# A change to a kernel

A Trainium2 kernel in raw Bass for eight cores. Each change is traced through the code before it is run; then its result is given, and at the end why.

## The inputs

From the reference program:

~~~python
kernel_name = 'mk_hybrid_d1_jaxref_1024_02ed6e'
~~~

The reference program's inputs, by name, type and shape, before any split over the cores:

~~~text
L0_attn_a_x: float32 [16, 2048, 1024]
L0_attn_a_Wq: float32 [1024, 1024]
L0_attn_a_bq: float32 [1024]
L0_attn_a_Wk: float32 [1024, 1024]
L0_attn_a_bk: float32 [1024]
L0_attn_a_Wv: float32 [1024, 1024]
L0_attn_a_bv: float32 [1024]
L0_attn_a_Wo: float32 [1024, 1024]
L0_attn_b_Wq: float32 [1024, 1024]
L0_attn_b_Wk: float32 [1024, 1024]
L0_attn_b_Wv: float32 [1024, 1024]
L0_attn_b_Wo: float32 [1024, 1024]
L0_attn_b_bo: float32 [1024]
L0_ffn_Wp1: float32 [1024, 128]
L0_ffn_bp1: float32 [128]
L0_ffn_Wp2: float32 [128, 8]
L0_ffn_bp2: float32 [8]
L0_ffn_W1: float32 [8, 1024, 2048]
L0_ffn_b1: float32 [8, 2048]
L0_ffn_W2: float32 [8, 2048, 1024]
L0_ffn_b2: float32 [8, 1024]
L0_ffn_Wo: float32 [1024, 1024]
L0_ffn_bo: float32 [1024]
~~~

## The kernel

This version passes the check below. Parts that the changes do not touch are left out, as marked.

~~~python
import numpy as np
from contextlib import ExitStack
import concourse.bass as bass
import concourse.mybir as mybir
from concourse.bass_utils import run_bass_kernel_spmd
from concourse.bass_core_rust import IndirectOffsetOnAxis
F32 = mybir.dt.float32
BF16 = mybir.dt.bfloat16
I32 = mybir.dt.int32
ALU = mybir.AluOpType
AX = mybir.AxisListType
AF = mybir.ActivationFunctionType
B, S, D = 16, 2048, 1024
H, HD = 16, 64
NSEQ = 2
NT = S // 128
NG = S // 512
NCH = D // 128
FF = 2048
NFC = FF // 128
NEXP, NAV = 8, 128
INV_SCALE_A = 1.0 / 32.0
SCALE_B = float(64 ** -0.25)
EPS_LN = 1e-5
EPS_B = 1e-6
TWO_PI_HI = float(np.float32(2 * np.pi))
TWO_PI_LO = float(2 * np.pi - np.float64(np.float32(2 * np.pi)))
KB = 1024
SEMS = (
# ... lines 30 to 99 left out
    def __init__(self):
        self.at = {}
        self.n = {}
        self.known = False
    def again(self):
        self.n = {}
        self.known = True
    def N(self, sem, key=None, by=1):
        self.n[sem] = self.n.get(sem, 0) + by
        if key is not None:
            self.at[sem, key] = self.n[sem]
        return by
    def V(self, sem, key):
        return self.at[sem, key] if self.known else self.at.get((sem, key), 1)
    def last(self, sem):
        return self.n[sem]
def emit(nc, T):
    N, V, last = T.N, T.V, T.last
    es = ExitStack()
    xin = nc.dram_tensor("xin", [NSEQ, S, D], F32, kind="ExternalInput")
    yout = nc.dram_tensor("yout", [NSEQ, S, D], F32, kind="ExternalOutput")
    xs = nc.dram_tensor("xs", [NSEQ, S, D], F32, kind="Internal")
    wks = nc.dram_tensor("wks", [128, NCH, D], BF16, kind="Internal")
# ... lines 123 to 132 left out
    ]:
        dr[name] = nc.dram_tensor(name, shape, F32, kind="ExternalInput")
    sm = {name: es.enter_context(nc.semaphore(name)) for name in SEMS}
    place = [16512]
    def sb(name, shape, dt=F32):
        n = 4 if dt in (F32, I32) else 2
        for k in shape[1:]:
            n *= k
        t = nc.alloc_sbuf_tensor_at(name, shape, dt, offset=place[0])
        place[0] += (n + 31) // 32 * 32
        assert place[0] <= nc.sbuf_usable_end, name
        return t
# ... lines 145 to 161 left out
    def put(off, name, shape, dt=F32):
        place[0] = area + int(off * KB)
        return sb(name, shape, dt)
# ... lines 165 to 168 left out
    w_k = put(80, "a_wk", [128, NCH, D], BF16)
# ... lines 170 to 200 left out
    def layer(n, w1, w2, wo, h, xnT, rs, bo, xn, xt, more):
        f = Layer()
        f.w1 = [put(w1[i], f"w1s{n}{i}", [128, NCH, FF], BF16) for i in range(2)]
        f.w2 = [[put(o[i], f"w2s{n}{s}{i}", [128, 8, D], BF16) for i in range(2)]
                for s, o in enumerate((w2, (w1[0], w1[0] + 16)))]
        f.wo = put(wo, f"wof{n}", [128, NCH, D], BF16)
        f.h = put(h, f"h_sb{n}", [128, NFC, 512], BF16)
# ... lines 208 to 214 left out
    F_ = {1: layer(1, (0, 64), (136, 48), 32, 96, (152, 112), 120, 128, 132, 160, 192),
# ... lines 216 to 235 left out
    R_ = {(1, 0): router_place("a", 180, 184), (1, 1): router_place("f1", 200, 196),
# ... lines 237 to 248 left out
    kmin = sb("kmin", [128, D])
    qn_ = sb("qn_", [128, 2, D], BF16)
    ek = put(176, "ek", [128, D], BF16)
    kp = sb("kp", [128, 2, D], BF16)
    vb = sb("vb", [128, 2, D], BF16)
    qts = sb("qts", [128, 2, NCH, 128], BF16)
    cn = sb("cn", [128, 2, NCH, 128], BF16)
    af = sb("af", [128, 2, NCH, 128], BF16)
    bbo_bc = sb("bbo_bc", [128, D])
    mx16 = sb("mx16", [128, H])
    sm16 = sb("sm16", [128, H])
    kk = sb("kk", [128, 2, NCH])
    rk = sb("rk", [128, 2, NCH])
    def extra(j):
        return (j - 9) // 2 if j in (9, 11, 13, 15) else None
    def b_slot(k):
        return (k + 4) % 6
    wide = [es.enter_context(nc.psum_tensor(f"wide{i}", [128, 2, 512], F32)) for i in range(2)]
    bank = [es.enter_context(nc.psum_tensor(f"bank{i}", [128, 512], F32)) for i in range(4, 8)]
    half = [wide[0][:, 0, :], wide[0][:, 1, :], wide[1][:, 0, :], wide[1][:, 1, :]] + [b[:] for b in bank]
    def flip(i):
        return half[i].bitcast(BF16).rearrange("p (c t) -> p c t", c=NCH)
    def dsrc(n, s):
        return {"a": xin, "f": xs, "b": xs}[PH[n]][s]
    def ddst(n, s):
        return yout[s] if n == len(PH) - 1 else xs[s]
    def rows(ap, t):
        return ap[t * 128:(t + 1) * 128, :]
    PH = ("a", "f", "b", "f")
    def ln_buf(s, t):
        return t % 4 if s == 0 else 1 if t < 8 else 1 + t % 2
    def o_buf(s, t):
        return 0 if t < 12 else ((0, 2, 3, 0), (0, 1, 2, 3))[s][t - 12]
    def ln_sem(s, t):
        return "lnv" if s == 1 and t < 8 else "lna"
    def pool_init(g):
        g.memset(ident[:], 0.0).then_inc(sm["const"], N("const"))
        g.memset(psw[:], 0.0).then_inc(sm["const"], N("const"))
        g.memset(mask2[:], 1.0).then_inc(sm["const"], N("const"))
        g.memset(sels[:], 0.0).then_inc(sm["const"], N("const"))
        g.wait_ge(sm["const"], last("const"))
        g.affine_select(out=ident[:], in_=ident[:], compare_op=ALU.not_equal,
                        fill=1.0, base=0, pattern=[[-1, 128]], channel_multiplier=1)
        p3 = psw[:].rearrange("p (i two) -> p i two", two=2)
        g.affine_select(out=p3[:, :, 0], in_=p3[:, :, 0], compare_op=ALU.not_equal,
                        fill=-1.0, base=-1, pattern=[[-2, 64]], channel_multiplier=1)
        g.affine_select(out=p3[:, :, 1], in_=p3[:, :, 1], compare_op=ALU.not_equal,
                        fill=1.0, base=0, pattern=[[-2, 64]], channel_multiplier=1)
        g.affine_select(out=mask2[:, 0:1], in_=mask2[:, 0:1], compare_op=ALU.is_ge,
                        fill=0.0, base=63, pattern=[[0, 1]], channel_multiplier=-1)
        for b in range(NG):
            s4 = sels[:, b, :].rearrange("p (h i two) -> p h i two", h=2, two=2)
            g.affine_select(out=s4, in_=s4, compare_op=ALU.not_equal, fill=1.0, base=-32 * b,
                            pattern=[[0, 2], [-1, 32], [0, 2]], channel_multiplier=1)
        g.memset(v_sb[:, 6:, :, 64:128], 1.0)
        g.memset(one1[:], 1.0)
        g.memset(mhalf[:], -0.5)
        g.memset(lnk[:], float(-np.log(SCALE_B)))
        g.iota(pos[:], pattern=[[1, 512]], base=0, channel_multiplier=0, allow_small_or_imprecise_dtypes=True)
        g.iota(rev8[:], pattern=[[-1, NEXP]], base=NEXP, channel_multiplier=0,
               allow_small_or_imprecise_dtypes=True)
        ins = g.iota(grid[:], pattern=[[128, NFC]], base=0, channel_multiplier=1,
               allow_small_or_imprecise_dtypes=True)
        ins.then_inc(sm["const"], N("const"))
        for b in range(NG):
            g.wait_ge(sm["const"], last("const"))
            g.memset(poff[32 * b:32 * b + 32, :], float(512 * b)).then_inc(sm["const"], N("const"))
        g.wait_ge(sm["const"], last("const"))
        f3 = frow[:].rearrange("p (b i) -> p b i", b=NG)
        for i in range(32):
            ins = g.memset(f3[:, :, i], float(np.float32(10000.0 ** (-i / 32.0))))
        ins.then_inc(sm["const"], N("const", "all"))
    def place(key):
        return 8 + key[1] if key[0] == 3 and key[1] < 4 else key[-1] % 8
    def pool_rstd(g, key):
        i = place(key)
        g.wait_ge(sm["lns"], V("lns", key))
        g.tensor_scalar(rn[:, i, 0:1], mv[:, i, 1:2], EPS_LN, None, ALU.add).then_inc(sm["lnr"], N("lnr"))
        g.wait_ge(sm["lnr"], last("lnr"))
        g.tensor_tensor(rn[:, i, 0:1], rn[:, i, 0:1], mhalf[:, 0:1], ALU.pow).then_inc(sm["lnr"], N("lnr"))
        g.wait_ge(sm["lnr"], last("lnr"))
        g.tensor_scalar(rn[:, i, 1:2], mv[:, i, 0:1], rn[:, i, 0:1], -1.0, ALU.mult, ALU.mult
                        ).then_inc(sm["lnr"], N("lnr", key))
    def load_w(g, n, nm, dst, src):
        for hf in range(2):
            g.dma_start(dst[:, hf * 4:hf * 4 + 4, :],
                        src.rearrange("(c p) j -> p c j", p=128)[:, hf * 4:hf * 4 + 4, :]
                        ).then_inc(sm[f"{nm}{hf}"], N(f"{nm}{hf}", n, 16))
    def pool_attn_a(g, n):
        load_w(g, n, "wk", w_k, dr["aWkT"])
        load_w(g, n, "wv", w_v, dr["aWvT"])
        load_w(g, n, "wq", w_q, dr["aWqT"])
        load_w(g, n, "wo", w_o, dr["aWoT"])
        for s in range(NSEQ):
# ... lines 343 to 359 left out
            if s == 0:
                g.wait_ge(sm["wks"], V("wks", n))
            g.memset(v_sb[:, 0:6, :, 64:128], 1.0).then_inc(sm["ones"], N("ones", s))
            for c in range(NCH):
# ... lines 364 to 380 left out
    def pool_cos(g, sem, key, c, g_):
        g.wait_ge(sm[sem], V(sem, key))
        prev = before_chunk(key, 2)
        if prev:
            g.wait_ge(sm["rope"], V("rope", prev))
        g.tensor_tensor(rt1[:, c % 2, :], raw[:, c % 2, :], cos_t[:, g_ * 512:(g_ + 1) * 512], ALU.mult
                        ).then_inc(sm["pt1"], N("pt1", key))
    CHUNKS = [(s, k, g_, c) for s in range(NSEQ) for k, g_ in
              [("k", 0), ("k", 1), ("k", 2), ("k", 3), ("q", 0), ("q", 1), ("q", 2), ("q", 3)]
              for c in range(NCH)]
    def before_chunk(key, by):
        i = CHUNKS.index(key) - by
        return CHUNKS[i] if i >= 0 else None
    def gather_w1(g, n, s, cs):
        for c in cs:
            g.indirect_dma_start(F_[n].w1[s][:, c, :], None, dr["fW1"][:],
                                 IndirectOffsetOnAxis(idxw1[:, s, c:c + 1], 0)
                                 ).then_inc(sm[f"g1{c}"], N(f"g1{c}", (n, s), 16))
            if c == NCH - 1:
                g.indirect_dma_start(b1f[:, s, :], None, dr["fb1r"][:], IndirectOffsetOnAxis(idxb[:, s:s + 1], 0)
                                     ).then_inc(sm["gb1"], N("gb1", (n, s), 16))
    def gather_w2(g, n, s, cs):
        for c in cs:
            if c >= 8:
                g.wait_ge(sm[f"g2{c % 8}"], V(f"g2{c % 8}", (n, s, c - 8)))
            g.indirect_dma_start(F_[n].w2[s][c // 8][:, c % 8, :], None, dr["fW2"][:],
                                 IndirectOffsetOnAxis(idxw2[:, s, c:c + 1], 0)
                                 ).then_inc(sm[f"g2{c % 8}"], N(f"g2{c % 8}", (n, s, c), 16))
            if c == NFC - 1:
                g.indirect_dma_start(b2f[:, s, :], None, dr["fb2r"][:], IndirectOffsetOnAxis(idxb[:, s:s + 1], 0)
                                     ).then_inc(sm["gb2"], N("gb2", (n, s), 16))
    def pool_router_ones(g, n, s):
        g.wait_ge(sm["rl3"], V("rl3", (n, s)))
        g.memset(R_[n, s].ones[:], 1.0).then_inc(sm["rpl"], N("rpl", (n, s, "ones")))
    def pool_router(g, n, s):
        r = R_[n, s]
        g.wait_ge(sm["rdv"], V("rdv", (n, s, "var")))
        g.tensor_tensor(r.var[:], r.var[:], mhalf[:, 0:1], ALU.pow).then_inc(sm["rpl"], N("rpl", (n, s, "rstd")))
    def pool_ffn(g, n):
        f = F_[n]
        if n == 1:
            g.wait_ge(sm["pv"], V("pv", (1, NG * NCH * NT - 1)))
            gather_w2(g, n, 0, range(8, NFC))
            g.wait_ge(sm["om"], V("om", (0, 1, NT - 1, 1)))
        g.wait_ge(sm["bo3"], V("bo3", n))
        load_w(g, n, "wo", f.wo, dr["fWo"])
# ... lines 427 to 460 left out
    def pool_attn_b(g, n):
# ... lines 462 to 465 left out
        for j in range(nj):
            if j % NT == 0:
                if j > 0:
                    g.wait_ge(sm["om"], V("om", (n, j - 2, 1)))
                g.memset(af[:, j % 2, :, 0:64], 0.0).then_inc(sm["az"], N("az", (n, j)))
            g.wait_ge(sm["lna"], V("lna", (n, j)))
            if j == 0:
                g.wait_ge(sm["bo"], V("bo", n))
# ... lines 474 to 493 left out
            if 0 <= i < 4:
                gather_w1(g, 3, 0, range(2 * i, 2 * i + 2))
            elif 4 <= i < 8:
                gather_w2(g, 3, 0, range(2 * i - 8, 2 * i - 6))
            elif i == 8:
                g.wait_ge(sm["bq_"], V("bq_", (n, nj - 1, 1)))
                gather_w2(g, 3, 0, range(8, NFC))
    def pool_program(g):
        pool_init(g)
        pool_attn_a(g, 0)
        pool_ffn(g, 1)
        pool_attn_b(g, 2)
        pool_ffn(g, 3)
    stores = [0]
    def load_x(sy, n, key, sem, dst, s, t):
        sy.dma_start(dst, rows(dsrc(n, s), t)).then_inc(sm[sem], N(sem, key, 16))
    def store_x(sy, n, key, src, s, t):
        i = stores[0] % 4
        if stores[0] >= 4:
            sy.wait_ge(sm[f"sd{i}"], last(f"sd{i}"))
        T.at["slot", key] = i
        sy.dma_start(rows(ddst(n, s), t), src).then_inc(sm[f"sd{i}"], N(f"sd{i}", key, 16))
        stores[0] += 1
    def stored(sy, key):
        i = T.at.get(("slot", key), 0)
        sy.wait_ge(sm[f"sd{i}"], V(f"sd{i}", key))
    def all_stored(sy):
        for i in range(4):
            sy.wait_ge(sm[f"sd{i}"], last(f"sd{i}"))
    def load_kv(sy, s, t):
        b = ln_buf(s, t)
        load_x(sy, 0, (0, s, t), f"ld{b}", x_buf[b], s, t)
    def load_o(sy, s, t):
        b = o_buf(s, t)
        load_x(sy, 0, (0, "o", s, t), f"ld{b}", x_buf[b], s, t)
    def store_o(sy, s, t):
        sy.wait_ge(sm["res"], V("res", (0, s, t, 1)))
        store_x(sy, 0, (0, s, t), x_buf[o_buf(s, t)], s, t)
    def load_router(sy, n, s):
        r = R_[n, s]
        sy.dma_start(r.xl[:], xs[s, S - 1:S, :].rearrange("o (c p) -> p (o c)", p=128),
                     allow_slow_non_contiguous=True).then_inc(sm["xl"], N("xl", (n, s), 16))
        sy.dma_start(r.wp1[:], dr["fWp1"].rearrange("(c p) f -> p c f", p=128)
                     ).then_inc(sm["rl0"], N("rl0", (n, s), 16))
        sy.dma_start(r.bp1[:], dr["fbp1"][:]).then_inc(sm["rl1"], N("rl1", (n, s), 16))
        sy.dma_start(r.wp2[:], dr["fWp2"][:]).then_inc(sm["rl2"], N("rl2", (n, s), 16))
        sy.dma_start(r.bp2[:], dr["fbp2"][0:1, :].partition_broadcast(128)
                     ).then_inc(sm["rl3"], N("rl3", (n, s), 16))
    def sp_attn_a(sy, n):
        sy.dma_start(bq_c[:], dr["abq_fm"][:]).then_inc(sm["bq"], N("bq", n, 16))
        sy.dma_start(bk_c[:], dr["abk_fm"][:]).then_inc(sm["bk"], N("bk", n, 16))
        for t in range(NT):
            if t > 3:
                sy.wait_ge(sm["lna"], V("lna", (n, 0, t - 4)))
            load_kv(sy, 0, t)
            if t == 8:
                for hf in range(2):
                    sy.wait_ge(sm[f"wk{hf}"], V(f"wk{hf}", n))
                sy.dma_start(wks[:], w_k[:]).then_inc(sm["wks"], N("wks", n, 16))
        for s in range(NSEQ):
            for t in range(12):
                if t > 0:
                    stored(sy, (0, s, t - 1))
                elif s == 0:
                    sy.wait_ge(sm["lna"], V("lna", (n, 0, 12)))
                load_o(sy, s, t)
                for r in (2 * (t - 8), 2 * (t - 8) + 1):
                    if t >= 8 and s == 0:
                        if r > 0:
                            sy.wait_ge(sm["lnv"], V("lnv", (n, 1, r - 1)))
                        else:
                            sy.wait_ge(sm["lna"], V("lna", (n, 0, 13)))
                        load_kv(sy, 1, r)
                    elif t >= 8 and r < 4:
                        if r > 0:
                            sy.wait_ge(sm["lnv"], V("lnv", (1, r - 1)))
                        load_x(sy, 1, (1, "pre", r), "ldp", x_buf[1], 0, r)
                store_o(sy, s, t)
            if s == 0:
                sy.wait_ge(sm["wks"], V("wks", n))
                sy.wait_ge(sm["pv"], V("pv", (s, NG * NCH * NT - 1)))
                for hf in range(2):
                    sy.dma_start(w_k[:, hf * 4:hf * 4 + 4, :], wks[:, hf * 4:hf * 4 + 4, :]
                                 ).then_inc(sm[f"wr{hf}"], N(f"wr{hf}", n, 16))
                load_o(sy, s, 13)
                load_o(sy, s, 14)
                stored(sy, (0, s, 11))
                load_o(sy, s, 12)
                sy.wait_ge(sm["lnv"], V("lnv", (n, 1, 7)))
                load_kv(sy, 1, 8)
                store_o(sy, s, 12)
                stored(sy, (0, s, 12))
                load_o(sy, s, 15)
                store_o(sy, s, 13)
                stored(sy, (0, s, 13))
                load_kv(sy, 1, 9)
                for t in (14, 15):
                    store_o(sy, s, t)
                all_stored(sy)
                sy.wait_ge(sm["nrm"], V("nrm", (s, NG * NCH - 1)))
                load_router(sy, 1, 0)
                for t in range(10, NT):
                    sy.wait_ge(sm["lna"], V("lna", (n, 1, t - 2)))
                    load_kv(sy, 1, t)
                sy.wait_ge(sm["lna"], V("lna", (n, 1, NT - 2)))
            else:
                stored(sy, (0, s, 11))
                load_o(sy, s, 12)
                sy.wait_ge(sm["lnv"], V("lnv", (1, 3)))
                load_o(sy, s, 13)
                for k in range(4):
                    load_x(sy, 1, (1, k), f"ld{k + 4}", F_[1].xt[:, k, :], 0, k)
                sy.wait_ge(sm["pv"], V("pv", (s, NG * NCH * NT - 1)))
                load_o(sy, s, 14)
                load_o(sy, s, 15)
                for t in range(12, NT):
                    store_o(sy, s, t)
    def f_ld(k):
        return f"ld{(k + 4) % 8}"
    def sp_ffn(sy, n):
        f = F_[n]
        all_stored(sy)
        if n == 1:
            sy.wait_ge(sm["nrm"], V("nrm", (1, NG * NCH - 1)))
        else:
            sy.wait_ge(sm["lna"], V("lna", (2, NSEQ * NT - 1)))
        sy.dma_start(f.bo[:], dr["fbo"][0:1, :].partition_broadcast(128)).then_inc(sm["bo3"], N("bo3", n, 16))
        nk = NSEQ * NT
        for k in range(0 if n == 3 else 4, 8):
            load_x(sy, n, (n, k), f_ld(k), f.xt[:, k % 8, :], k // NT, k % NT)
        load_router(sy, n, 1)
        for k in range(nk):
            sy.wait_ge(sm["res"], V("res", (n, k, 1)))
            store_x(sy, n, (n, k), f.xt[:, k % 8, :], k // NT, k % NT)
            if k + 8 < nk:
                stored(sy, (n, k))
                load_x(sy, n, (n, k + 8), f_ld(k + 8), f.xt[:, k % 8, :], (k + 8) // NT, (k + 8) % NT)
            if k == nk - 5 and n == 1:
# ... lines 632 to 639 left out
    def load_b(sy, n, j):
        load_x(sy, n, (n, j), f"ld{b_slot(j)}", b_xt[:, b_slot(j), :], j // NT, j % NT)
    def sp_attn_b(sy, n):
        nk = NSEQ * NT
        for k in range(nk):
            sy.wait_ge(sm["res"], V("res", (n, k, 1)))
            store_x(sy, n, (n, k), b_xt[:, b_slot(k), :], k // NT, k % NT)
            if k + 6 < nk:
                stored(sy, (n, k))
                load_b(sy, n, k + 6)
            e = extra(k + 3)
            if e is not None:
                if e > 0:
                    sy.wait_ge(sm["lna"], V("lna", (3, e - 1)))
                stored(sy, (n, e))
                load_x(sy, 3, (3, "pre", e), "ldp", b_xe[:], 0, e)
            if k == NT:
                stored(sy, (n, NT - 1))
                load_router(sy, 3, 0)
    def sp_program(sy):
        sp_attn_a(sy, 0)
        sp_ffn(sy, 1)
        sp_attn_b(sy, 2)
        sp_ffn(sy, 3)
        all_stored(sy)
    def pe_flip(t, src, bk, sem, key):
        for c in range(NCH):
            ins = t.transpose(flip(bk)[:, c, :], src[:, c * 128:(c + 1) * 128], ident[:])
        ins.then_inc(sm[sem], N(sem, key))
    def slot_x(s, g_):
        return ring5[(3 * s + g_) % 5]
    def slot_q(s, g_):
        return ring5[(3 * s + 4 + g_) % 5]
    def pe_a_flip(t, n, s, tt):
        t.wait_ge(sm["lna"], V("lna", (n, s, tt)))
        if tt > 1 and ln_sem(s, tt - 2) == "lna":
            t.wait_ge(sm["tra"], V("tra", (n, s, tt - 2)))
        elif s > 0:
            t.wait_ge(sm["res"], V("res", (n, 0, NT - 1, tt % 2)))
            t.wait_ge(sm["trd"], V("trd", (n, s, 7)))
        pe_flip(t, a_xn[:], 6 + tt % 2, "tr", (n, s, tt))
    def pe_early_flip(t, sem_key):
        t.wait_ge(sm["lnv"], V("lnv", sem_key))
        pe_flip(t, a_xn[:], 6, "tr", sem_key)
    def pe_router(t, n, s, step, bk):
        r = R_[n, s]
        if step == 0:
            t.wait_ge(sm["xl"], V("xl", (n, s)))
            t.wait_ge(sm["rpl"], V("rpl", (n, s, "ones")))
            ins = t.matmul(half[bk][:, 0:8], r.ones[:], r.xl[:], start=True, stop=True)
        elif step == 1:
            t.wait_ge(sm["rdv"], V("rdv", (n, s, "sq")))
            ins = t.matmul(half[bk][:, 8:16], r.ones[:], r.xq[:], start=True, stop=True)
        elif step == 2:
            t.wait_ge(sm["rdv"], V("rdv", (n, s, "xl")))
            t.wait_ge(sm["rl0"], V("rl0", (n, s)))
# ... lines 696 to 703 left out
    def pe_chunk(t, n, s, kind, g_, c, w, wname):
        key = (s, kind, g_, c)
        prev = before_chunk(key, 2)
        if prev and prev[1:3] in (("k", 0), ("k", 1), ("k", 2), ("k", 3), ("q", 0)):
            t.wait_ge(sm["kev"], V("kev", prev))
        for cc in range(NCH):
            if c == 0 and cc % 4 == 0:
                t.wait_ge(sm[f"{wname}{cc // 4}"], V(f"{wname}{cc // 4}", n))
            ins = t.matmul(half[c % 2], w[:, cc, c * 128:(c + 1) * 128], slot_x(s, g_)[:, cc, :],
                           start=(cc == 0), stop=(cc == NCH - 1))
        ins.then_inc(sm["kmm"], N("kmm", key))
    def pe_swap(t, s, kind, g_, c):
        key = (s, kind, g_, c)
        t.wait_ge(sm["kev"], V("kev", key))
        prev = before_chunk(key, 2)
        if prev and prev[1:3] in (("k", 0), ("k", 1), ("k", 2), ("k", 3), ("q", 0)):
            t.wait_ge(sm["rope"], V("rope", (prev, "t2")))
        t.matmul(half[2 + c % 2], psw[:], raw[:, c % 2, :], start=True, stop=True
                 ).then_inc(sm["pmm"], N("pmm", key))
    def pe_tables(t):
        t.wait_ge(sm["tab"], V("tab", "cos"))
        t.wait_ge(sm["sin"], V("sin", "sin"))
        for i in range(2 * NG):
            if i > 1:
                t.wait_ge(sm["sin"], V("sin", i - 2))
            t.matmul(half[4 + i % 2], sels[:, i // 2, :], tcs[:, i % 2, :], start=True, stop=True
                     ).then_inc(sm["frq"], N("frq", i))
    def pe_out_mm(t, s, qg, u, cc, bk):
        tl, hf = u // 2, u % 2
        return t.matmul(half[bk], slot_q(s, qg)[:, cc, tl * 128:(tl + 1) * 128],
                        w_o[:, cc, hf * 512:(hf + 1) * 512], start=(cc == 0), stop=(cc == NCH - 1))
    def pe_last_out(t, n, s, u):
        if u == 0:
            t.wait_ge(sm["nrm"], V("nrm", (s, NG * NCH - 1)))
        else:
            uu = (NG - 1) * 8 + u - 2
            t.wait_ge(sm["res"], V("res", (n, s, uu // 2, uu % 2)))
        for cc in range(NCH):
            ins = pe_out_mm(t, s, NG - 1, u, cc, 6 + u % 2)
        ins.then_inc(sm["om"], N("om", (n, s, (NG - 1) * 4 + u // 2, u % 2)))
    def pe_v(t, n, s, i, after):
        g_, tl, hf = i // 8, i // 2 % 4, i % 2
        if after is not None:
            t.wait_ge(sm["vev"], V("vev", (s, after)))
        for cc in range(NCH):
            if s == 0 and i < 2 and cc % 4 == 0:
                t.wait_ge(sm[f"wv{cc // 4}"], V(f"wv{cc // 4}", n))
            ins = t.matmul(half[4 + hf], slot_x(s, g_)[:, cc, tl * 128:(tl + 1) * 128],
                           w_v[:, cc, hf * 512:(hf + 1) * 512], start=(cc == 0), stop=(cc == NCH - 1))
        ins.then_inc(sm["vmm"], N("vmm", (s, i)))
    def v_order(s):
        return list(range(NG * 8)) if s == 0 else [12, 13] + [i for i in range(NG * 8) if i not in (12, 13)]
    def pe_attn_a(t, n, s):
        vo = v_order(s)
        if s == 0:
            for tt in range(4):
                pe_a_flip(t, n, s, tt)
            pe_tables(t)
        else:
            for hh in range(2):
                t.wait_ge(sm["nev"], V("nev", (0, NG * NCH - 1, hh)))
                pe_v(t, n, s, vo[hh], None)
            pe_early_flip(t, (n, 1, 7))
            t.wait_ge(sm["trd"], V("trd", (n, 1, 7)))
            for u in range(8):
                pe_last_out(t, n, 0, u)
        for g_ in range(NG):
            if ln_sem(s, g_ * 4 + 3) == "lna":
                t.wait_ge(sm["tra"], V("tra", (n, s, g_ * 4 + 3)))
            for c in range(NCH):
                pe_chunk(t, n, s, "k", g_, c, w_k, "wr" if s else "wk")
                if (g_, c) != (0, 0):
                    pe_swap(t, *before_chunk((s, "k", g_, c), 1))
# ... lines 777 to 779 left out
                if s == 1 and (g_, c) in ((1, 3), (2, 0), (2, 5), (3, 4)):
                    if g_ == 1:
                        t.wait_ge(sm["vev"], V("vev", (s, 12)))
                    pe_router(t, 1, 0, ((1, 3), (2, 0), (2, 5), (3, 4)).index((g_, c)), 4)
        for j, i in enumerate(vo):
            if s == 1 and j < 2:
                continue
# ... lines 787 to 799 left out
        def place_of(i):
            return i // 128, i // 16 % 8, i % 16
        def scores(i):
            qg, hp, kc = place_of(i)
            if kc == 0 and qg > 0:
                t.wait_ge(sm["rope"], V("rope", (s, "q", qg, hp)))
            for hh in range(2):
                r = slice(hh * 64, hh * 64 + 64)
                ins = t.matmul(wide[i % 2][:, hh, :], k_sb[r, hp, kc * 128:(kc + 1) * 128],
                               slot_q(s, qg)[r, hp, :], start=True, stop=True)
            ins.then_inc(sm["st"], N("st", (s, i)))
        def values(i):
            qg, hp, kc = place_of(i)
            for hh in range(2):
                if kc == 0 and i > 0:
                    t.wait_ge(sm["nev"], V("nev", (s, i // 16 - 1, hh)))
                ins = t.matmul(half[4 + hh], v_sb[:, kc, hp, hh * 64:hh * 64 + 128], e_sb[:, i % 4, hh * 512:(hh + 1) * 512],
                               start=(kc == 0), stop=(kc == NT - 1))
            ins.then_inc(sm["pv"], N("pv", (s, i)))
        def between(i):
# ... lines 820 to 838 left out
            if kc >= 8 and qg > 0:
                cc = kc - 8
                if r == 0:
                    t.wait_ge(sm["nrm"], V("nrm", (s, (qg - 1) * 8 + cc)))
                    if cc == 0:
                        for hf in range(2):
                            t.wait_ge(sm[f"wo{hf}"], V(f"wo{hf}", n))
                if cc == 0 and not (qg == 1 and r == 0):
                    u = (qg - 1) * 8 + r - 1
                    t.wait_ge(sm["res"], V("res", (n, s, u // 2, u % 2)))
                ins = pe_out_mm(t, s, qg - 1, r, cc, 7)
                if kc == 15:
                    ins.then_inc(sm["om"], N("om", (n, s, (qg - 1) * 4 + r // 2, r % 2)))
        n_st = NG * NCH * NT
        scores(0)
# ... lines 854 to 864 left out
    def f_flip(t, n, k):
        t.wait_ge(sm["lna"], V("lna", (n, k)))
        if k > 5:
            t.wait_ge(sm["trd"], V("trd", (n, k - 2)))
        pe_flip(t, F_[n].xn[:, k % 2, :], 6 + k % 2, "tr", (n, k))
# ... lines 870 to 885 left out
    def pe_ffn(t, n, done):
        f = F_[n]
        for G in range(2 * NG):
# ... lines 889 to 893 left out
            for jc in range(NCH):
# ... lines 895 to 904 left out
                if G == 1 and jc % 2 == 0:
                    if jc == 0:
                        t.wait_ge(sm["res"], V("res", (n, 3, 0)))
                    pe_router(t, n, 1, jc // 2, 4)
                flips = (3, 4, 6, 7) if G == 0 else (1, 3, 5, 7)
                if jc in flips and G + 1 < 2 * NG:
                    if G == 0 and jc == 3:
                        t.wait_ge(sm["res"], V("res", (0, 1, NT - 1, 1) if n == 1 else (2, NSEQ * NT - 1, 1)))
                    f_flip(t, n, (G + 1) * 4 + flips.index(jc))
            if G == 2 * NG - 1 and n == 1:
                t.wait_ge(sm["trd"], V("trd", (n, 8 * NG - 2)))
                b_flip(t, 2, 0)
            for u in range(8):
                tl, hf = u // 2, u % 2
                k = G * 4 + tl
                if G > 0 or u > 1:
                    t.wait_ge(sm["res"], V("res", (n, k - 1, hf)))
                if G == 1 and u == 0:
                    t.wait_ge(sm["rdv"], V("rdv", (n, 1, "lg")))
                for jc in range(NCH):
# ... lines 925 to 928 left out
                    ins = t.matmul(half[4 + hf], f.rs[:, jc, tl * 128:(tl + 1) * 128],
                                   f.wo[:, jc, hf * 512:(hf + 1) * 512], start=(jc == 0), stop=(jc == NCH - 1))
                ins.then_inc(sm["om"], N("om", (n, k, hf)))
    def b_flip(t, n, j):
        t.wait_ge(sm["lna"], V("lna", (n, j)))
        if j > 1:
            t.wait_ge(sm["qte"], V("qte", (n, j - 2)))
        pe_flip(t, b_xn[:, j % 2, :], 6 if j == 0 else 5, "tr", (n, j))
    def pe_attn_b(t, n):
        nj = NSEQ * NT
        C = [wide[1][:, 0, :].rearrange("p (c e) -> p c e", c=4), wide[1][:, 1, :].rearrange("p (c e) -> p c e", c=4)]
        att8 = half[4].rearrange("p (c t) -> p c t", c=NCH)
        ks8 = half[4][:, 0:16].rearrange("p (c b) -> p c b", c=NCH)
        def proj(j, w, wname, b0, sem):
            for hf in range(2):
                for cc in range(NCH):
                    if j == 0 and cc % 4 == 0:
                        t.wait_ge(sm[f"{wname}{cc // 4}"], V(f"{wname}{cc // 4}", n))
                    ins = t.matmul(half[b0 + hf], b_xnT[:, j % 2, cc, :], w[:, cc, hf * 512:(hf + 1) * 512],
                                   start=(cc == 0), stop=(cc == NCH - 1))
                ins.then_inc(sm[sem], N(sem, (n, j, hf)))
# ... lines 950 to 980 left out
        for j in range(nj + 1):
# ... lines 982 to 997 left out
            if j < nj:
                if j > 1:
                    t.wait_ge(sm["res"], V("res", (n, j - 2, 1)))
                proj(j, x_k, "wk", 6, "bk_")
            else:
# ... lines 1003 to 1008 left out
            if e is not None:
                t.wait_ge(sm["lna"], V("lna", (3, e)))
                pe_flip(t, b_xne[:], 5, "tr", (3, e))
            if 0 <= step < 4:
# ... lines 1013 to 1024 left out
            if step == 2:
                t.wait_ge(sm["rac"], V("rac", (3, 0)))
            elif 0 <= step < 4:
                t.wait_ge(sm["rdv"], V("rdv", (3, 0, ("sum", "sum2", "", "lg")[step])))
            if j + 1 < nj:
# ... lines 1030 to 1033 left out
            if p >= 0:
# ... lines 1035 to 1039 left out
                for hf in range(2):
                    for c in range(NCH):
                        if p == 0 and c % 4 == 0:
                            t.wait_ge(sm[f"wo{c // 4}"], V(f"wo{c // 4}", n))
                        ins = t.matmul(half[6 + hf], af[:, p % 2, c, :], x_o[:, c, hf * 512:(hf + 1) * 512],
                                       start=(c == 0), stop=(c == NCH - 1))
                    ins.then_inc(sm["om"], N("om", (n, p, hf)))
    def pe_program(t):
        t.wait_ge(sm["const"], V("const", "all"))
        t.matmul(half[0][:, 0:1], frow[:], one1[0:1, :], start=True, stop=True).then_inc(sm["frq"], N("frq", "col"))
        for s in range(NSEQ):
            pe_attn_a(t, 0, s)
        pe_ffn(t, 1, 0)
        pe_attn_b(t, 2)
        pe_ffn(t, 3, 6)
    def dve_tables(v):
        def step(ins, key=None):
            ins.then_inc(sm["tab"], N("tab", key))
            v.wait_ge(sm["tab"], last("tab"))
# ... lines 1059 to 1075 left out
    def dve_stats(v, key, x, ld, ldkey):
        i = place(key)
        v.wait_ge(sm[ld], V(ld, ldkey))
        for h2 in range(2):
            ins = v.bn_stats(st6[:, i % 8, h2, :], x[:, h2 * 512:(h2 + 1) * 512])
        ins.then_inc(sm["lns"], N("lns"))
        v.wait_ge(sm["lns"], last("lns"))
        v.bn_aggr(mv[:, i, :], st6[:, i % 8, :, :]).then_inc(sm["lns"], N("lns", key))
    def dve_early(v, key, prev, ld, ldkey):
        dve_stats(v, key, x_buf[1], ld, ldkey)
        if prev:
            v.wait_ge(sm["tr"], V("tr", prev))
        v.wait_ge(sm["lnr"], V("lnr", key))
        i = place(key)
        v.tensor_scalar(a_xn[:], x_buf[1], rn[:, i, 0:1], rn[:, i, 1:2], ALU.mult, ALU.add
                        ).then_inc(sm["lnv"], N("lnv", key))
    def dve_early_out(v, key, dst):
        v.wait_ge(sm["tr"], V("tr", key))
        v.tensor_copy(dst, flip(6)).then_inc(sm["trd"], N("trd", key))
    def dve_kv_stats(v, s, t):
        b = ln_buf(s, t)
        dve_stats(v, (0, s, t), x_buf[b], f"ld{b}", (0, s, t))
    def dve_rotate(v, key, psem, bk, dst):
        s, kind, g_, c = key
        v.wait_ge(sm[psem], V(psem, key))
        v.tensor_tensor(rt2[:, c % 2, :], half[bk], sin_t[:, g_ * 512:(g_ + 1) * 512], ALU.mult
                        ).then_inc(sm["rope"], N("rope", (key, "t2")))
        v.wait_ge(sm["rope"], last("rope"))
        v.wait_ge(sm["pt1"], V("pt1", key))
        v.tensor_tensor(dst, rt1[:, c % 2, :], rt2[:, c % 2, :], ALU.add).then_inc(sm["rope"], N("rope", key))
    def dve_last_out(v, s, u):
        dve_residual(v, s, (NG - 1) * 8 + u, 6 + u % 2)
    def dve_residual(v, s, u, bk):
        tt, hf = u // 2, u % 2
        b = o_buf(s, tt)
        if hf == 0:
            v.wait_ge(sm[f"ld{b}"], V(f"ld{b}", (0, "o", s, tt)))
        v.wait_ge(sm["om"], V("om", (0, s, tt, hf)))
        x = x_buf[b][:, hf * 512:(hf + 1) * 512]
        v.tensor_tensor(x, x, half[bk], ALU.add).then_inc(sm["res"], N("res", (0, s, tt, hf)))
    def dve_v(v, n, s, i):
        tt, hf = i // 2, i % 2
        v.wait_ge(sm["vmm"], V("vmm", (s, i)))
        v.tensor_tensor(v_sb[:, tt, hf * 4:hf * 4 + 4, :].rearrange("p c (b d) -> p c b d", b=3)[:, :, 0:3:2, :],
                        half[4 + hf].rearrange("p (c b d) -> p c b d", c=4, b=2),
                        bv_bc[:, hf * 512:(hf + 1) * 512].rearrange("p (c b d) -> p c b d", c=4, b=2),
                        ALU.add).then_inc(sm["vev"], N("vev", (s, i)))
    def dve_attn_a(v, n, s):
        vo = v_order(s)
        if s == 0:
            for tt in range(4):
                dve_kv_stats(v, s, tt)
            dve_tables(v)
        else:
            dve_early_out(v, (n, 1, 7), slot_x(1, 1)[:, :, 3 * 128:4 * 128])
            v.wait_ge(sm["bv"], V("bv", (n, s)))
            for i in vo[:2]:
                dve_v(v, n, s, i)
            for u in range(8):
                dve_last_out(v, 0, u)
        for g_ in range(NG):
            sl = slice(g_ * 512, (g_ + 1) * 512)
# ... lines 1138 to 1146 left out
        if s == 0:
            v.wait_ge(sm["bv"], V("bv", (n, s)))
            v.wait_ge(sm["wks"], V("wks", n))
        for i in vo[2 * s:]:
            dve_v(v, n, s, i)
        for c in range(NCH):
            dve_rotate(v, (s, "q", 0, c), "pmm", 2 + c % 2, slot_q(s, 0)[:, c, :])
        def evict(i):
            v.wait_ge(sm["pv"], V("pv", (s, i * 16 + 15)))
            if i > 0:
                v.wait_ge(sm["nrm"], V("nrm", (s, i - 1)))
            for hh in range(2):
                v.tensor_copy(pv_x[:, hh, :], half[4 + hh]).then_inc(sm["nev"], N("nev", (s, i, hh)))
        def normalize(i):
            dst = slot_q(s, i // 8)[:, i % 8, :]
            v.wait_ge(sm["nev"], last("nev"))
            v.tensor_copy(pv_s[0:64, :], pv_x[64:128, 0, :])
            v.tensor_copy(pv_s[64:128, :], pv_x[0:64, 1, :]).then_inc(sm["nrm"], N("nrm"))
            v.wait_ge(sm["nrm"], last("nrm"))
            v.reciprocal(pv_s[:], pv_s[:]).then_inc(sm["nrm"], N("nrm"))
            v.wait_ge(sm["nrm"], last("nrm"))
            for hh in range(2):
                r = slice(hh * 64, hh * 64 + 64)
                ins = v.tensor_tensor(dst[r, :], pv_x[r, hh, :], pv_s[r, :], ALU.mult)
            ins.then_inc(sm["nrm"], N("nrm", (s, i)))
        for i in range(NG * NCH + 1):
            qg, r = i // 8, i % 8
            if i > 0:
                evict(i - 1)
                if (i - 1) // 8 > 0:
                    dve_residual(v, s, i - 1 - 8, 7)
                early = r - 1 if qg == NG - 1 and r > 0 and (s == 0 or r < 5) else None
                if early is not None:
# ... lines 1180 to 1183 left out
            if qg == NG - 1 and s == 0:
                dve_early(v, (n, 1, r), (n, 1, r - 1) if r > 0 else (n, 0, NT - 1), "ld1", (n, 1, r))
            elif qg == NG - 1 and r < 4:
                dve_early(v, (1, r), (1, r - 1) if r > 0 else (n, 1, NT - 1), "ldp", (1, "pre", r))
            if qg + 1 < NG:
# ... lines 1189 to 1197 left out
    def dve_router(v, n, s, part, bk):
        r = R_[n, s]
        def step(ins, key=None):
            ins.then_inc(sm["rdv"], N("rdv", key and (n, s, key)))
            v.wait_ge(sm["rdv"], last("rdv"))
        if part != 2:
            v.wait_ge(sm["rpe"], V("rpe", (n, s, part)))
        if part == 0:
# ... lines 1206 to 1208 left out
            step(v.tensor_mul(r.xq[:], r.xl[:], r.xl[:]), "sq")
        elif part == 1:
            step(v.reduce_sum(r.var[:], half[bk][:, 8:16], axis=AX.X), "sum2")
            step(v.tensor_scalar(r.var[:], r.var[:], 1.0 / D, EPS_LN, ALU.mult, ALU.add), "var")
# ... lines 1213 to 1231 left out
    def dve_ffn(v, n):
        f = F_[n]
        def flip_out(k):
            v.wait_ge(sm["tr"], V("tr", (n, k)))
            v.tensor_copy(f.xnT[k // 4 % 2][:, :, k % 4 * 128:(k % 4 + 1) * 128], flip(6 + k % 2)
                          ).then_inc(sm["trd"], N("trd", (n, k)))
# ... lines 1238 to 1242 left out
        for G in range(2 * NG):
            for tl in range(4):
# ... lines 1245 to 1247 left out
                if G > 0:
                    v.wait_ge(sm["lna"], V("lna", (n, k)))
                else:
                    v.wait_ge(sm[f_ld(k)], V(f_ld(k), (n, k)))
# ... lines 1252 to 1266 left out
            for u in range(8):
                k, hf = G * 4 + u // 2, u % 2
                x = f.xt[:, k % 8, hf * 512:(hf + 1) * 512]
                v.wait_ge(sm["padd"], V("padd", (n, k)))
                v.wait_ge(sm["om"], V("om", (n, k, hf)))
                v.scalar_tensor_tensor(x, half[4 + hf], 0.3, x, ALU.mult, ALU.add
                                       ).then_inc(sm["res"], N("res", (n, k, hf)))
    def dve_attn_b(v, n):
        nj = NSEQ * NT
# ... lines 1276 to 1279 left out
        def residual(j):
            v.wait_ge(sm["padd"], V("padd", (n, j)))
            for hf in range(2):
                x = b_xt[:, b_slot(j), hf * 512:(hf + 1) * 512]
                v.wait_ge(sm["om"], V("om", (n, j, hf)))
                v.tensor_tensor(x, x, half[6 + hf], ALU.add).then_inc(sm["res"], N("res", (n, j, hf)))
        stored(v, (1, nj - 8))
        stored(v, (1, nj - 6))
# ... lines 1288 to 1340 left out
    def dve_program(v):
        for s in range(NSEQ):
            dve_attn_a(v, 0, s)
        dve_ffn(v, 1)
        dve_attn_b(v, 2)
        dve_ffn(v, 3)
    def act_tables(a):
        a.wait_ge(sm["tab"], V("tab", "ang"))
        a.activation(tsh[:], ang[:], AF.Sin, scale=0.5).then_inc(sm["sin"], N("sin", "half"))
        a.activation(tcs[:, 1, :], ang[:], AF.Sin).then_inc(sm["sin"], N("sin", "sin"))
        for i in range(2 * NG):
            b, dst = i // 2, (cos_t, sin_t)[i % 2]
            a.wait_ge(sm["frq"], V("frq", i))
            a.copy(dst[:, b * 512:(b + 1) * 512], half[4 + i % 2]).then_inc(sm["sin"], N("sin", i))
    def act_ln(a, key, x, dst):
        i = place(key)
        a.wait_ge(sm["lnr"], V("lnr", key))
        a.activation(dst, x, AF.Identity, bias=rn[:, i, 1:2], scale=rn[:, i, 0:1]
                     ).then_inc(sm["lna"], N("lna", key))
    def act_router(a, n, s, bk):
        r = R_[n, s]
        a.wait_ge(sm["rpe"], V("rpe", (n, s, 2)))
        a.wait_ge(sm["rl1"], V("rl1", (n, s)))
        a.activation(r.gate[:], half[bk][:, 16:17], AF.Gelu, bias=r.bp1[:]).then_inc(sm["rac"], N("rac", (n, s)))
    def act_attn_a(a, n, s):
        def tile(tt):
            if tt > 0:
                a.wait_ge(sm["tr"], V("tr", (n, s, tt - 1)))
            act_ln(a, (n, s, tt), x_buf[ln_buf(s, tt)], a_xn[:])
        def flip_out(tt):
            a.wait_ge(sm["tr"], V("tr", (n, s, tt)))
            a.copy(slot_x(s, tt // 4)[:, :, tt % 4 * 128:(tt % 4 + 1) * 128], flip(6 + tt % 2)
                   ).then_inc(sm["tra"], N("tra", (n, s, tt)))
        def chunk(kind, g_, c, bias):
            key = (s, kind, g_, c)
            a.wait_ge(sm["kmm"], V("kmm", key))
            prev = before_chunk(key, 2)
            if prev:
                psem = "pmm" if prev[1] == "k" or prev[2] == 0 else "qpm"
                a.wait_ge(sm[psem], V(psem, prev))
                a.wait_ge(sm["pt1"], V("pt1", prev))
            a.activation(raw[:, c % 2, :], half[c % 2], AF.Identity, bias=bias[:, c:c + 1]
                         ).then_inc(sm["kev"], N("kev", key))
# ... lines 1384 to 1411 left out
    def act_hidden(a, n, G, fc):
        s = G // NG
        a.wait_ge(sm["hm"], V("hm", (n, G, fc)))
        a.activation(F_[n].h[:, fc, :], half[fc % 2], AF.Gelu, bias=b1f[:, s, fc:fc + 1]
                     ).then_inc(sm["hev"], N("hev", (n, G, fc)))
    def act_ffn(a, n, done):
        f = F_[n]
        def tile(k):
            if k > 5:
                a.wait_ge(sm["tr"], V("tr", (n, k - 2)))
            act_ln(a, (n, k), f.xt[:, k % 8, :], f.xn[:, k % 2, :])
        for G in range(2 * NG):
# ... lines 1424 to 1434 left out
            if G > 0:
                a.wait_ge(sm["om"], V("om", (n, G * 4 - 1, 1)))
            for jc in range(NCH):
                a.wait_ge(sm["rm"], V("rm", (n, G, jc)))
# ... lines 1439 to 1453 left out
    def act_b_ln(a, n, j):
        if j > 1:
            a.wait_ge(sm["tr"], V("tr", (n, j - 2)))
        act_ln(a, (n, j), b_xt[:, b_slot(j), :], b_xn[:, j % 2, :])
    def act_attn_b(a, n):
        nj = NSEQ * NT
        att8 = half[4].rearrange("p (c t) -> p c t", c=NCH)
        def flip_out(j):
            a.wait_ge(sm["tr"], V("tr", (n, j)))
            if j > 1:
                a.wait_ge(sm["bv_"], V("bv_", (n, j - 2, 1)))
            a.copy(b_xnT[:, j % 2, :, :], flip(6 if j == 0 else 5)).then_inc(sm["tra"], N("tra", (n, j)))
# ... lines 1466 to 1478 left out
        def attention_out(j, b):
            if j % NT * 2 + b == 0:
                return
            a.wait_ge(sm["att"], V("att", (n, j, b)))
            if j > 1:
                a.wait_ge(sm["om"], V("om", (n, j - 2, 1)))
            a.copy(af[:, j % 2, :, b * 64:(b + 1) * 64], att8).then_inc(sm["aev"], N("aev", (n, j, b)))
        flip_out(0)
# ... lines 1487 to 1540 left out
    def act_program(a):
        for s in range(NSEQ):
            act_attn_a(a, 0, s)
        act_ffn(a, 1, 0)
        act_attn_b(a, 2)
        act_ffn(a, 3, 6)
    with nc.Block() as block:
        @block.tensor
        def _(e):
            pe_program(e)
        @block.vector
        def _(e):
            dve_program(e)
        @block.scalar
        def _(e):
            act_program(e)
        @block.gpsimd
        def _(e):
            pool_program(e)
        @block.sync
        def _(e):
            sp_program(e)
    es.close()
    return nc
def build_program():
    table = Table()
    emit(bass.Bass("TRN2", target_bir_lowering=False), table)
    table.again()
    return emit(bass.Bass("TRN2", target_bir_lowering=False), table)
def make_inputs(core, nseq, **w):
    def T(a):
        return np.ascontiguousarray(a.T)
# ... lines 1573 to 1591 left out
def kernel(**inputs):
    inputs = {k: np.asarray(v, dtype=np.float32) for k, v in inputs.items()}
    ncores = 8
    nc = build_program()
    in_maps = [make_inputs(core, NSEQ, **inputs) for core in range(ncores)]
    res = run_bass_kernel_spmd(nc, in_maps, core_ids=list(range(ncores)))
    out = np.empty((B, S, D), dtype=np.float32)
    for core in range(ncores):
        out[core * NSEQ:(core + 1) * NSEQ] = np.asarray(res.results[core]["yout"]).reshape(NSEQ, S, D)
    return out
~~~

## The check

Each version is built for the chip and then run in the instruction-level simulator with its race detector on. The run must end, and the outputs must be finite and agree with the reference within bounds. A version can fail by a data race, a semaphore race, a deadlock, NaN or inf, wrong values, a read of memory that it has not written, or a refusal by the build. The simulator fills memory that was never written with NaN and refuses most reads of bytes that still belong to an earlier tile.

## Change 1, to the kernel above

~~~diff
--- before.py
+++ after.py
@@ -276,9 +276,10 @@
         return ap[t * 128:(t + 1) * 128, :]
     PH = ("a", "f", "b", "f")
     def ln_buf(s, t):
-        return t % 4 if s == 0 else 1 if t < 8 else 1 + t % 2
+        return t % 4 if s == 0 else 1 if t < 8 else (2, 0, 1)[(t - 8) % 3]
     def o_buf(s, t):
-        return 0 if t < 12 else ((0, 2, 3, 0), (0, 1, 2, 3))[s][t - 12]
+        return 0 if t < 12 else ((0, 2, 3, 1), (0, 1, 2, 3))[s][t - 12]
+    LAST = ((13, 14, 12, 15), (12, 13, 14, 15))
     def ln_sem(s, t):
         return "lnv" if s == 1 and t < 8 else "lna"
     def pool_init(g):
@@ -570,32 +571,30 @@
                         load_x(sy, 1, (1, "pre", r), "ldp", x_buf[1], 0, r)
                 store_o(sy, s, t)
             if s == 0:
-                sy.wait_ge(sm["wks"], V("wks", n))
+                sy.wait_ge(sm["lnv"], V("lnv", (n, 1, 7)))
+                load_o(sy, s, 15)
                 sy.wait_ge(sm["pv"], V("pv", (s, NG * NCH * NT - 1)))
-                for hf in range(2):
-                    sy.dma_start(w_k[:, hf * 4:hf * 4 + 4, :], wks[:, hf * 4:hf * 4 + 4, :]
-                                 ).then_inc(sm[f"wr{hf}"], N(f"wr{hf}", n, 16))
                 load_o(sy, s, 13)
                 load_o(sy, s, 14)
                 stored(sy, (0, s, 11))
                 load_o(sy, s, 12)
-                sy.wait_ge(sm["lnv"], V("lnv", (n, 1, 7)))
-                load_kv(sy, 1, 8)
-                store_o(sy, s, 12)
-                stored(sy, (0, s, 12))
-                load_o(sy, s, 15)
-                store_o(sy, s, 13)
-                stored(sy, (0, s, 13))
-                load_kv(sy, 1, 9)
-                for t in (14, 15):
+                sy.wait_ge(sm["wks"], V("wks", n))
+                for hf in range(2):
+                    sy.dma_start(w_k[:, hf * 4:hf * 4 + 4, :], wks[:, hf * 4:hf * 4 + 4, :]
+                                 ).then_inc(sm[f"wr{hf}"], N(f"wr{hf}", n, 16))
+                for i, t in enumerate(LAST[s]):
                     store_o(sy, s, t)
+                    if i in (1, 3):
+                        stored(sy, (0, s, LAST[s][i - 1]))
+                        load_kv(sy, 1, 8 + i // 2)
                 all_stored(sy)
+                load_kv(sy, 1, 10)
                 sy.wait_ge(sm["nrm"], V("nrm", (s, NG * NCH - 1)))
                 load_router(sy, 1, 0)
-                for t in range(10, NT):
-                    sy.wait_ge(sm["lna"], V("lna", (n, 1, t - 2)))
+                for t in range(11, NT):
+                    sy.wait_ge(sm["lna"], V("lna", (n, 1, t - 3)))
                     load_kv(sy, 1, t)
-                sy.wait_ge(sm["lna"], V("lna", (n, 1, NT - 2)))
+                sy.wait_ge(sm["lna"], V("lna", (n, 1, NT - 1)))
             else:
                 stored(sy, (0, s, 11))
                 load_o(sy, s, 12)
@@ -733,14 +732,16 @@
         return t.matmul(half[bk], slot_q(s, qg)[:, cc, tl * 128:(tl + 1) * 128],
                         w_o[:, cc, hf * 512:(hf + 1) * 512], start=(cc == 0), stop=(cc == NCH - 1))
     def pe_last_out(t, n, s, u):
+        tt = LAST[s][u // 2]
         if u == 0:
             t.wait_ge(sm["nrm"], V("nrm", (s, NG * NCH - 1)))
+        elif u == 1:
+            t.wait_ge(sm["res"], V("res", (n, s, (NG - 1) * 4 - 1, 1)))
         else:
-            uu = (NG - 1) * 8 + u - 2
-            t.wait_ge(sm["res"], V("res", (n, s, uu // 2, uu % 2)))
+            t.wait_ge(sm["res"], V("res", (n, s, LAST[s][u // 2 - 1], u % 2)))
         for cc in range(NCH):
-            ins = pe_out_mm(t, s, NG - 1, u, cc, 6 + u % 2)
-        ins.then_inc(sm["om"], N("om", (n, s, (NG - 1) * 4 + u // 2, u % 2)))
+            ins = pe_out_mm(t, s, NG - 1, tt % 4 * 2 + u % 2, cc, 6 + u % 2)
+        ins.then_inc(sm["om"], N("om", (n, s, tt, u % 2)))
     def pe_v(t, n, s, i, after):
         g_, tl, hf = i // 8, i // 2 % 4, i % 2
         if after is not None:
@@ -1104,7 +1105,7 @@
         v.wait_ge(sm["pt1"], V("pt1", key))
         v.tensor_tensor(dst, rt1[:, c % 2, :], rt2[:, c % 2, :], ALU.add).then_inc(sm["rope"], N("rope", key))
     def dve_last_out(v, s, u):
-        dve_residual(v, s, (NG - 1) * 8 + u, 6 + u % 2)
+        dve_residual(v, s, LAST[s][u // 2] * 2 + u % 2, 6 + u % 2)
     def dve_residual(v, s, u, bk):
         tt, hf = u // 2, u % 2
         b = o_buf(s, tt)
~~~

### Trace

1. The hunks, in order.
 - `ln_buf`: tiles (1, 8..15) of the K/V pass move from buffers 1, 2, 1, 2... to 2, 0, 1, 2, 0, 1, 2, 0.
 - `o_buf`: tile (0, 15) moves from x_buf[0] to x_buf[1]. `LAST` gives the order of the last four output tiles: 13, 14, 12, 15 for s = 0, and 12..15 for s = 1.
 - `sp_attn_a`, s = 0 tail: the order of loads, stores and the `w_k` restore, the load of (1, 10), the waits `t - 3`, and the final `NT - 1`. Semaphores ld0 to ld3, sd0 to sd3, wr0, wr1.
 - `pe_last_out`: tile order, `res` waits and `om` keys. Banks 6 and 7.
 - `dve_last_out`: same order on VectorE.

2. x_buf[1] and load_o(0, 15). The last early tile (1, 7) is read by `dve_early`: bn_stats, then the tensor_scalar that increments `lnv` (n, 1, 7). SP now waits exactly that, then issues the load. Could SP be waiting for an lnv that itself needs SP? Tile (1, 7) is loaded at t = 11, r = 7, before `store_o(sy, 0, 11)`. The store waits res (0, 0, 11, 1), made by VectorE at i = 32 (u = 23), while lnv 7 is made at i = 31. The wait is already satisfied. ld1 sees (1, 7), then o15; the first had landed, since lnv depends on it, so no increment of o15 can serve the wait for (1, 7).

3. x_buf[2], x_buf[3] and x_buf[0] for 13, 14, 12. 13 and 14 load after the wait for the last `pv` of s = 0. Their former readers under the names `x_buf[2]` and `x_buf[3]` are LN tiles (0, 14) and (0, 15), finished before any attention. 12 goes to x_buf[0] after `stored(sy, (0, s, 11))`. The buffers of the four tiles are 2, 3, 0, 1, all distinct, so no output load waits on another tile of this group.

4. Stores, by hand. Twelve stores precede, so 13 takes sd0, 14 sd1, 12 sd2, 15 sd3.
 - i = 0: store 13.
 - i = 1: store 14, `stored` 13, load_kv(1, 8) into `ln_buf(1,8)` = 2, the buffer of 13.
 - i = 2: store 12.
 - i = 3: store 15, `stored` LAST[0][2] = 12, load_kv(1, 9) into buffer 0, the buffer of 12.
 - `all_stored`, then load_kv(1, 10) into buffer 1, the buffer of 15.
 Each load follows the full completion of the store that reads the same bytes. Per the Trainium skill's page on DMA, only the full increment proves that the data has landed. Each sd has one store in flight, because `store_x` waits `last` of its slot.

5. Loop 11..15. t = 11 waits lna (1, 8), buffer 2, held by 8. t = 12 waits lna 9, buffer 0. t = 13 waits 10, buffer 1. t = 14 waits 11, buffer 2. t = 15 waits 12, buffer 0. The lna increment comes from the activation that reads the buffer. It depends on lnr, which depends on the statistics, so both readers are done. Each ld has one load in flight.

6. Entry to s = 1. The t = 0 trip has no wait of its own and writes x_buf[0]. That buffer holds (1, 15), so the old wait for `NT - 2` would be too weak. The new wait is `V("lna", (n, 1, NT - 1))`, which closes it. The pre loads into x_buf[1] have no wait at r = 0; that buffer last held (1, 13), whose lna is earlier on the same ScalarE queue. load_o(1, 13) into buffer 1 follows lnv (1, 3). load_o(1, 14) into buffer 2 and load_o(1, 15) into buffer 3 follow the s = 1 pv wait.
 Could lna (1, 15) need something SP issues later? PE needs the router tensors at chunks (1,3)..(3,4). `load_router(sy, 1, 0)` is issued before the loop. wr0 and wr1 are issued earlier still. The output loads after this point feed only attention residuals.

7. Does the delayed load_kv(1, 8) make a cycle? It now waits res 13 and, through store 14, res 14. On VectorE the s = 1 branch is printed: early_out, two dve_v, eight `dve_last_out`, and only then the g_ loop. Statistics of tile 8 lie in the omitted lines of that loop or later; the s = 0 tail after `early` has omitted lines too, which cannot be read here. PE likewise does all eight `pe_last_out` before its chunk loop. Those need nrm, res, om and the loads of output tiles 13, 14, 12 and 15 only, none of them tile 8. Within the printed code no cycle appears.

8. `pe_last_out`, s = 0.
 - u = 0: tt = 13, bank 6, column index 13 % 4 * 2 = 2, so tl = 1 and hf = 0. Bank 6 was released by the wait for trd (n, 1, 7).
 - u = 1: bank 7 was last drained by residual u = 23, which is (11, 1); the wait is (NG-1)*4-1 = 11, half 1. Agrees.
 - u = 2: tt = 14, waits res (13, 0), bank 6. u = 4: tt = 12, waits res (14, 0). u = 7: tt = 15, waits res (12, 1), bank 7.
 VectorE: residual index 26, 27, 28, 29, 24, 25, 30, 31; the om keys (0, 0, tt, hf) match PE's order, and the bank is 6 + u % 2 on both sides. The ld wait at hf = 0 names ld2, ld3, ld0, ld1, matching the loads.
 For s = 1 the formula gives 12 + (u - 2)//2, as before, so calls from omitted lines see the same waits.

9. Other users of reordered keys. `pe_a_flip` at tt = 8, 9 waits res (n, 0, NT - 1, tt % 2). Tile 15 is still last, so banks 6 and 7 are drained. Semaphore values come from the key table, so SP's waits for res 13, 14, 12, 15 rise in the order of VectorE's increments. The DRAM rows use t, so placement in xs is unchanged; the router reads row S-1 after all_stored.

10. The `w_k` restore. It is still after the pv wait and has the wks wait just before it. The readers wait wr0 and wr1 at c = 0. It sits behind `stored` 11 and load 12, neither of which needs w_k. Closed.

11. Does x_buf[0] share bytes with something live while it holds (1, 9..15)? The placement lines are left out. The earlier version let load_o(1, 0) write it once lna (1, 14) was reached, while the late router steps and chunks could be running. The router buffers therefore cannot share it safely even there; anything that dies sooner cannot be seen.

12. Weighing. The riskiest new access is load_o(1, 0) into x_buf[0], which was just used for K/V tile 15; the wait for lna (n, 1, NT - 1) orders it. The next is load_kv(1, 8), closed by `stored` of 13. No fault follows from the printed lines. What remains is hidden aliasing and hidden queue order. The forecast is a pass.

Verdict before the run: it passes the check (chance of passing: 88 in 100).

### Result

The version passed the check. It also gave the right result on a Trainium2 chip.

## Why change 1 passed

A near version failed with a data race:

~~~text
RaceCondition: Single-core race (core 0)
WRITE(a_xt_80) without proper synchronization with prior op WRITE(a_xt_80) that updates ld0 to 320, but this WRITE only waited on ld0 >= 304. Both are SDMA packets (numbered per (queue, engine) ring, over the whole run, in the order their producers registered them): prior is packets on HWDGE queue of SP (qSPDynamicHW) engines 0,1,2,3,4,5,6,7,8,9,10,11,12,13,14,15 (#73 on engine 0); current is packets on HWDGE queue of SP (qSPDynamicHW) engines 0,1,2,3,4,5,6,7,8,9,10,11,12,13,14,15 (#74 on engine 0): same ring (engine 0), but no packet from #73 up to (not including) #74 carries DMB or WB, and a [cut]
[cut]
~~~

From that version to this one:

~~~diff
--- before.py
+++ after.py
@@ -595,5 +595,5 @@
                     sy.wait_ge(sm["lna"], V("lna", (n, 1, t - 3)))
                     load_kv(sy, 1, t)
-                sy.wait_ge(sm["lna"], V("lna", (n, 1, NT - 2)))
+                sy.wait_ge(sm["lna"], V("lna", (n, 1, NT - 1)))
             else:
                 stored(sy, (0, s, 11))
~~~

The easiest place to break was the first output load of the second sequence. `load_o(sy, 1, 0)` has no wait of its own at `t = 0` and writes `x_buf[0]`. In the kernel before the change, the second sequence's K/V tiles used only buffers 1 and 2, so buffer 0 was already free there after `all_stored(sy)`. The new `ln_buf` puts tiles 9, 12 and 15 into buffer 0. `sy.wait_ge(sm["lna"], V("lna", (n, 1, NT - 1)))` therefore has to cover tile 15. Its activation follows the statistics, which wait for that tile's load.

The near version waited only for `NT - 2`. Counting `ld0` by 16:
- K/V tiles 0, 4, 8, 12 give 64.
- Twelve output tiles give 256.
- Output tile 12 gives 272.
- K/V tiles (1, 9), (1, 12), (1, 15) give 288, 304, 320.

The message's prior write, which updates `ld0` to 320, is thus the load of tile 15. The current write, likely `load_o(sy, 1, 0)`, knew only of 304, tile 12. The rule comes from the message and the Trainium skill's DMA page: on one queue, a DMA's write is not ordered after an earlier DMA's write by the queue alone.

The trace in hindsight. The forecast was right. Step 6 decided it: it found that the `t = 0` trip has no wait, that buffer 0 holds (1, 15), and that a wait for `NT - 2` "would be too weak". The near version's race is exactly that. Steps 4 and 5 close other buffer reuses, and their slots, buffers and waits recount correctly, as do the residual indices in step 8. Step 7 (no cycle around tile 8) and step 11 (other tensors sharing bytes with `x_buf[0]`) rested partly on left-out lines; the pass settles both for the simulator, and the chip run gave the right result.

To carry over. When a change of buffer rotation gives a buffer a new last user, find the next load into it that has no wait of its own, and check that the wait before it covers the new last tile, since the shared DMA queue does not order the two writes.
